# Linear-attention recurrence: engine assignment of the k·v and q·state products, in-place scan, three-slot rotation, resident PSUM operand and scatter spacing

A Trainium2 kernel in raw Bass, reviewed for correctness before it was run.

## The reference

~~~python
import numpy as np
import jax
import jax.numpy as jnp
def _softmax(x, axis=-1):
    return jax.nn.softmax(x, axis=axis)
def _gelu(x):
    return jax.nn.gelu(x, approximate=True)
def _silu(x):
    return jax.nn.silu(x)
def _sigmoid(x):
    return jax.nn.sigmoid(x)
def _layernorm(x, axis=-1, eps=1e-05):
    m = jnp.mean(x, axis=axis, keepdims=True)
    v = jnp.var(x, axis=axis, keepdims=True)
    return (x - m) / jnp.sqrt(v + eps)
def _scatter_add(tgt, idx, src, axis=0):
    return tgt.at[idx].add(src)
def _segment_sum(src, seg, n):
    return jax.ops.segment_sum(src, seg, n)
kernel_name = 'mk_recurrent_d1_jaxref_r8_0e30f8'
def setup_inputs(seed: int=0):
    np.random.seed(seed)
    _w = jnp.asarray
    def _L0_attn_setup():
        import jax, jax.numpy as jnp
        import numpy as np
        D_MODEL = 256
        N_HEAD = 16
        MLP_HIDDEN = 704
        NORMALIZER = 16.0
        def rmsnorm(x, w, eps=1e-05):
            return x * jax.lax.rsqrt(jnp.mean(x * x, axis=-1, keepdims=True) + eps) * w
        def _reference_tuple_inner(x, Wq, Wk, Wkg1, Wkg2, bkg2, Wv, Wg, bg, Wo, ln1_w, ln2_w, W1, W3, W2):
            B, L, d = x.shape
            H = N_HEAD
            hd = d // H
            kd = d // 2 // H
            scaling = (d // H) ** (-0.5)
            xn = rmsnorm(x, ln1_w)
            q = xn @ Wq
            k = xn @ Wk * scaling
            gk = jax.nn.log_sigmoid(xn @ Wkg1 @ Wkg2 + bkg2) / NORMALIZER
            v = xn @ Wv
            g = xn @ Wg + bg
            split = lambda t, dh: t.reshape(B, L, H, dh).transpose(1, 0, 2, 3)
            qh, kh, gh = (split(q, kd), split(k, kd), split(gk, kd))
            vh = split(v, hd)
            S0 = jnp.zeros((B, H, kd, hd), x.dtype)
            def step(S, inp):
                qt, kt, vt, gt = inp
                S = S * jnp.exp(gt)[..., None] + kt[..., None] * vt[..., None, :]
                ot = jnp.einsum('bhk,bhkd->bhd', qt, S)
                return (S, ot)
            Sf, o = jax.lax.scan(step, S0, (qh, kh, vh, gh))
            mu = jnp.mean(o, axis=-1, keepdims=True)
            var = jnp.var(o, axis=-1, keepdims=True)
            o = (o - mu) * jax.lax.rsqrt(var + 1e-05)
            o = o.transpose(1, 0, 2, 3).reshape(B, L, d)
            o = jax.nn.silu(g) * o
            x = x + o @ Wo
            xn2 = rmsnorm(x, ln2_w)
            x = x + jax.nn.silu(xn2 @ W1) * (xn2 @ W3) @ W2
            return (x, Sf)
        key = jax.random.key(seed)
        d, B, L, Hd = (D_MODEL, 2, 512, MLP_HIDDEN)
        ks = jax.random.split(key, 12)
        w = lambda k, shape, s=0.02: jax.random.normal(k, shape, jnp.float32) * s
        return {'x': jax.random.normal(ks[0], (B, L, d), jnp.float32), 'Wq': w(ks[1], (d, d // 2)), 'Wk': w(ks[2], (d, d // 2)), 'Wkg1': w(ks[3], (d, 16)), 'Wkg2': w(ks[4], (16, d // 2)), 'bkg2': jnp.zeros((d // 2,), jnp.float32), 'Wv': w(ks[5], (d, d)), 'Wg': w(ks[6], (d, d)), 'bg': jnp.zeros((d,), jnp.float32), 'Wo': w(ks[7], (d, d)), 'ln1_w': jnp.ones((d,), jnp.float32), 'ln2_w': jnp.ones((d,), jnp.float32), 'W1': w(ks[8], (d, Hd)), 'W3': w(ks[9], (d, Hd)), 'W2': w(ks[10], (Hd, d))}
    _L0_attn_in = _L0_attn_setup()
    def _L0_ffn_setup():
        import jax, jax.numpy as jnp
        import numpy as np
        TOP_K = 4
        NUM_EXPERTS = 16
        key = jax.random.key(seed)
        ks = jax.random.split(key, 6)
        B, S, H, I, E = (2, 128, 256, 224, NUM_EXPERTS)
        return {'x': jax.random.normal(ks[0], (B, S, H), dtype=jnp.float32), 'router_w': jax.random.normal(ks[1], (E, H), dtype=jnp.float32) * 0.02, 'expert_bias': jnp.zeros((E,), dtype=jnp.float32), 'gate_proj': jax.random.normal(ks[2], (E, H, I), dtype=jnp.float32) * 0.02, 'up_proj': jax.random.normal(ks[3], (E, H, I), dtype=jnp.float32) * 0.02, 'down_proj': jax.random.normal(ks[4], (E, I, H), dtype=jnp.float32) * 0.02}
    _L0_ffn_in = _L0_ffn_setup()
    _d = {'L0_attn_x': _L0_attn_in['x'], 'L0_attn_Wq': _L0_attn_in['Wq'], 'L0_attn_Wk': _L0_attn_in['Wk'], 'L0_attn_Wkg1': _L0_attn_in['Wkg1'], 'L0_attn_Wkg2': _L0_attn_in['Wkg2'], 'L0_attn_bkg2': _L0_attn_in['bkg2'], 'L0_attn_Wv': _L0_attn_in['Wv'], 'L0_attn_Wg': _L0_attn_in['Wg'], 'L0_attn_bg': _L0_attn_in['bg'], 'L0_attn_Wo': _L0_attn_in['Wo'], 'L0_attn_ln1_w': _L0_attn_in['ln1_w'], 'L0_attn_ln2_w': _L0_attn_in['ln2_w'], 'L0_attn_W1': _L0_attn_in['W1'], 'L0_attn_W3': _L0_attn_in['W3'], 'L0_attn_W2': _L0_attn_in['W2'], 'L0_ffn_router_w': _L0_ffn_in['router_w'], 'L0_ffn_expert_bias': _L0_ffn_in['expert_bias'], 'L0_ffn_gate_proj': _L0_ffn_in['gate_proj'], 'L0_ffn_up_proj': _L0_ffn_in['up_proj'], 'L0_ffn_down_proj': _L0_ffn_in['down_proj']}
    _x0 = _d['L0_attn_x']
    _d['L0_attn_x'] = jax.random.normal(jax.random.fold_in(jax.random.key(seed), 1), (4, 512, 256), dtype=_x0.dtype)
    del _x0
    return _d
def reference(L0_attn_x, L0_attn_Wq, L0_attn_Wk, L0_attn_Wkg1, L0_attn_Wkg2, L0_attn_bkg2, L0_attn_Wv, L0_attn_Wg, L0_attn_bg, L0_attn_Wo, L0_attn_ln1_w, L0_attn_ln2_w, L0_attn_W1, L0_attn_W3, L0_attn_W2, L0_ffn_router_w, L0_ffn_expert_bias, L0_ffn_gate_proj, L0_ffn_up_proj, L0_ffn_down_proj):
    def _L0_attn_ref(x, Wq, Wk, Wkg1, Wkg2, bkg2, Wv, Wg, bg, Wo, ln1_w, ln2_w, W1, W3, W2):
        import jax, jax.numpy as jnp
        import numpy as np
        D_MODEL = 256
        N_HEAD = 16
        MLP_HIDDEN = 704
        NORMALIZER = 16.0
        def rmsnorm(x, w, eps=1e-05):
            return x * jax.lax.rsqrt(jnp.mean(x * x, axis=-1, keepdims=True) + eps) * w
        def _reference_tuple_inner(x, Wq, Wk, Wkg1, Wkg2, bkg2, Wv, Wg, bg, Wo, ln1_w, ln2_w, W1, W3, W2):
            B, L, d = x.shape
            H = N_HEAD
            hd = d // H
            kd = d // 2 // H
            scaling = (d // H) ** (-0.5)
            xn = rmsnorm(x, ln1_w)
            q = xn @ Wq
            k = xn @ Wk * scaling
            gk = jax.nn.log_sigmoid(xn @ Wkg1 @ Wkg2 + bkg2) / NORMALIZER
            v = xn @ Wv
            g = xn @ Wg + bg
            split = lambda t, dh: t.reshape(B, L, H, dh).transpose(1, 0, 2, 3)
            qh, kh, gh = (split(q, kd), split(k, kd), split(gk, kd))
            vh = split(v, hd)
            S0 = jnp.zeros((B, H, kd, hd), x.dtype)
            def step(S, inp):
                qt, kt, vt, gt = inp
                S = S * jnp.exp(gt)[..., None] + kt[..., None] * vt[..., None, :]
                ot = jnp.einsum('bhk,bhkd->bhd', qt, S)
                return (S, ot)
            Sf, o = jax.lax.scan(step, S0, (qh, kh, vh, gh))
            mu = jnp.mean(o, axis=-1, keepdims=True)
            var = jnp.var(o, axis=-1, keepdims=True)
            o = (o - mu) * jax.lax.rsqrt(var + 1e-05)
            o = o.transpose(1, 0, 2, 3).reshape(B, L, d)
            o = jax.nn.silu(g) * o
            x = x + o @ Wo
            xn2 = rmsnorm(x, ln2_w)
            x = x + jax.nn.silu(xn2 @ W1) * (xn2 @ W3) @ W2
            return (x, Sf)
        return _reference_tuple_inner(x, Wq, Wk, Wkg1, Wkg2, bkg2, Wv, Wg, bg, Wo, ln1_w, ln2_w, W1, W3, W2)[0]
    def _L0_ffn_ref(x, router_w, expert_bias, gate_proj, up_proj, down_proj):
        import jax, jax.numpy as jnp
        import numpy as np
        TOP_K = 4
        NUM_EXPERTS = 16
        logits = jnp.einsum('bsh,eh->bse', x, router_w) + expert_bias
        scores = jax.nn.softmax(logits, axis=-1)
        top_w, top_idx = jax.lax.top_k(scores, TOP_K)
        top_w = top_w / jnp.sum(top_w, axis=-1, keepdims=True)
        g = jnp.einsum('bsh,khe->bske', x, gate_proj)
        u = jnp.einsum('bsh,khe->bske', x, up_proj)
        act = jax.nn.silu(g) * u
        out = jnp.einsum('bske,keh->bskh', act, down_proj)
        sel = jnp.take_along_axis(out, top_idx[..., None], axis=2)
        return jnp.sum(sel * top_w[..., None], axis=2)
    x = L0_attn_x
    xn = _layernorm(x, axis=-1)
    s = _L0_attn_ref(xn, L0_attn_Wq, L0_attn_Wk, L0_attn_Wkg1, L0_attn_Wkg2, L0_attn_bkg2, L0_attn_Wv, L0_attn_Wg, L0_attn_bg, L0_attn_Wo, L0_attn_ln1_w, L0_attn_ln2_w, L0_attn_W1, L0_attn_W3, L0_attn_W2)
    g = _silu(_L0_ffn_ref(xn, L0_ffn_router_w, L0_ffn_expert_bias, L0_ffn_gate_proj, L0_ffn_up_proj, L0_ffn_down_proj))
    x = x + s * g
    return x
_drawn_inputs = setup_inputs
def setup_inputs(seed=0):
    import zlib
    import numpy as np
    out = dict(_drawn_inputs(seed))
    spreads = {'L0_attn_bkg2': (0.0, 0.8),
     'L0_attn_bg': (0.0, 0.8),
     'L0_attn_ln1_w': (1.0, 0.6),
     'L0_attn_ln2_w': (1.0, 0.6),
     'L0_ffn_expert_bias': (0.0, 0.8)}
    factors = {'L0_attn_Wq': 8.0,
     'L0_attn_Wk': 8.0,
     'L0_attn_Wkg1': 8.0,
     'L0_attn_Wkg2': 8.0,
     'L0_attn_Wv': 8.0,
     'L0_attn_Wg': 8.0,
     'L0_attn_Wo': 8.0,
     'L0_attn_W1': 8.0,
     'L0_attn_W3': 8.0,
     'L0_attn_W2': 8.0,
     'L0_ffn_router_w': 8.0,
     'L0_ffn_gate_proj': 8.0,
     'L0_ffn_up_proj': 8.0,
     'L0_ffn_down_proj': 8.0}
    for name, (base, spread) in spreads.items():
        noise = np.random.default_rng([zlib.crc32(name.encode()), seed]).standard_normal(out[name].shape)
        drawn = base * np.exp(spread * noise) if base else spread * noise
        out[name] = jnp.asarray(drawn.astype(out[name].dtype))
    for name, factor in factors.items():
        out[name] = (out[name] * factor).astype(out[name].dtype)
    return out
~~~

## The kernel before

This version passed the check below.

Parts that the change does not touch are left out, as marked.

~~~python
from contextlib import ExitStack
import concourse.bass as bass
from concourse import mybir
F32 = mybir.dt.float32
F32R = mybir.dt.float32r
F16 = mybir.dt.float16
I32 = mybir.dt.int32
U32 = mybir.dt.uint32
ALU = mybir.AluOpType
ACT = mybir.ActivationFunctionType
AX = mybir.AxisListType
P = 128
EPS = 1e-5
RSQRT_MAGIC = 0x5F3759DF
NEG_HALF_MAGIC = RSQRT_MAGIC - 0x400000 + 0x40000000
NEWTON = 3
def sem_chain(eng, sem, base, per=0, it=0, between=None):
    count = [base]
    def step(ins):
        if ins is None:
            return count[0]
        count[0] += 1
# ... lines 23 to 28 left out
def build_block(nc, x, Wq, Wk, Wkg1, Wkg2, bkg2, Wv, Wg, bg, Wo, ln1_w, ln2_w, W1, W3, W2,
                router_w, expert_bias, gate_proj, up_proj, down_proj, out):
    B, L, D = x.shape
    T = B * L
    NT = T // P
    TPB = L // P
    KC = D // P
    E, _, I = gate_proj.shape
    F = W1.shape[1]
    QK = Wq.shape[1]
    R = Wkg1.shape[1]
    H = 16
    KD = QK // H
    HD = D // H
    DH = HD // KC
    KS = float(HD) ** -0.5
    NORMALIZER = 16.0
    TOP = 4
    SLOT_TILES = -(-(T * TOP // P + E - 1) // 4) * 4
    SLOTS = SLOT_TILES * P
    USED_TILES = (T * TOP + E * (P - 1)) // P
    assert USED_TILES == SLOT_TILES - 1
    PAIR = 2
    FILL_ROWS = 2 * PAIR * P
    FILLS = SLOTS // FILL_ROWS
    assert FILLS * FILL_ROWS == SLOTS and T % P == 0
    ROW = D + 2 + E
    SCALE_C, TOKEN_C, WEIGHT_C = D, D + 1, D + 2
    HK = I // 2
    IC = 2
    assert QK == P and D == 2 * P and B * H * KD * HD == 4 * P * HD and L == 512
    QC, KCOL, ZC, VC, GC = 0, QK, 2 * QK, 3 * QK, 3 * QK + D
    WA = 3 * QK + 2 * D
    FT = [(c * P, min(P, F - c * P)) for c in range((F + P - 1) // P)]
    NF = len(FT)
    FULL = F // P * P
    REST = F - FULL
    assert 2 * REST == P
    HP = [slice(0, P)] * (NF - 1) + [slice(REST, P)]
    xr = x.rearrange("b l d -> (b l) d").rearrange("(t p) d -> p t d", p=P)
    outr = out.rearrange("b l d -> (b l) d").rearrange("(t p) d -> p t d", p=P)
    v_dram = nc.dram_tensor("v_scratch", (B, HD, H, L), F32, kind="Internal").ap()
    rows_dram = nc.dram_tensor("rows_scratch", (SLOTS, ROW), F32, kind="Internal").ap()
    y_dram = [nc.dram_tensor(f"y_scratch{i}", (T + P, D), F32, kind="Internal").ap() for i in range(2)]
    with ExitStack() as ctx:
        def sem(name):
            return ctx.enter_context(nc.semaphore(name))
        def sb(name, shape, dt, scope=ctx):
            return scope.enter_context(nc.sbuf_tensor(name, shape, dt))
# ... lines 78 to 108 left out
        shift = sb("shift", [P, 2, NT], F32)
        ctmp = sb("ctmp", [P, NT], F32)
        lg = sb("lg", [P, NT, E], F32)
        w13_raw = sb("w13_raw", [P, KC, 2 * F], F32)
        att = ExitStack()
        q_sb = sb("q_sb", [P, T], F32, att)
        k_sb = sb("k_sb", [P, T], F32, att)
        a_sb = sb("a_sb", [P, T], F32, att)
        vrep = sb("vrep", [P, 2, 2, L], F32, att)
        kv = sb("kv", [P, 2, 2, L], F32, att)
        st = sb("st", [P, 2, 2, L], F32, att)
        qs = sb("qs", [P, 2, 2, L], F32, att)
        sb("fill1", [P, KC * 2 * I], F32, att)
        g_sb = sb("g_sb", [P, KC, T], F32, att)
        wo = sb("wo", [P, KC, D], F32, att)
        w13 = sb("w13", [P, 2, KC, 2 * F], F16, att)
        w2 = sb("w2", [P, NF, D], F32, att)
        pre = ExitStack()
        w_a = sb("w_a", [P, 2, KC, WA], F16, pre)
        rw = sb("rw", [P, 2, KC, E], F16, pre)
        pre1 = ExitStack()
# ... lines 130 to 169 left out
        pre2.close()
        sq = sb("sq", [P, TPB, D], F32, att)
        gs = sb("gs", [P, KC, L], F32, att)
        on = sb("on", [P, TPB, D], F32, att)
        an2 = sb("an2", [P, TPB, D], F32, att)
        ghead = [sb(f"ghead{i}", [P, TPB * H], F32, att) for i in range(3)]
        grow = [sb(f"grow{i}", [P, TPB], F32, att) for i in range(4)]
        att.close()
        UN = 16
        w_gu_f = sb("w_gu", [P, E + 1, KC * 2 * I], F32)
        w_gu = w_gu_f[:, :, :].bitcast(F16).rearrange("p e (a c n) -> p e a c n", a=2, c=KC)
        gu_raw = w_gu_f[:, :, :].rearrange("p e (c n) -> p e c n", c=KC)
        X = sb("X", [P, UN, ROW], F32)
# ... lines 183 to 188 left out
        xback_f = sb("xback", [P, NT, D], F32)
        wd = sb("wd", [HK, E, IC, D], F32)
        sum_f = w_gu_f[:, :, :].rearrange("p e n -> p (e n)")
        turn_ps = ctx.enter_context(nc.psum_tensor("turn_ps", [P, 2, 512], F32))
        mm_ps = ctx.enter_context(nc.psum_tensor("mm_ps", [P, 4, 512], F32))
        sum_ps = ctx.enter_context(nc.psum_tensor("sum_ps", [P, 2, 512], F32))
        PS = T0, T1 = [turn_ps[:, i, :] for i in range(2)]
        M = [mm_ps[:, i, :] for i in range(4)]
        O0, O1 = [sum_ps[:, i, :] for i in range(2)]
        K_BANK, A_BANK = M[3], O1
        SUM_BANKS = [T0, T1] + M + [O0, O1]
        NBANK = 3
        s = {n: sem(n) for n in """
            const_pool const_dve x_in0 x_in1 x_in2 x_in3 wqk_in wv_in wg_in wz_in ln1_in bz_in bg_in late_in stats ln_chain ln_ready
            an_ready anhi_ready anlo_ready xn_ready wk1_t wk1_copied wz_ready rw_t wprep_act wprep_dve w13_in
            wo_in w2_in zero_fill tp_ready proj_ready evac_act evac_dve z_ready zs_ready
            a_ready dve_chain pool_chain act_chain exp_ready m16_ready cum_ready route_ready own_ready own_turned ex_in
            scatter zero_slot zero_row bz_neg wv_mean wv_ready dve_max vt_ready vt_out0 vt_out1 prep_done vr_in0 vr_in1
            k_bank a_bank kv_ready st_ready qs_ready gla_used oT_evac pool_turn act_turn tpo_ready sq_ready
            head_dve on_ready tpb_ready gs_ready og_ready wo_ready xb_ready ms_ready
            row_dve row_rstd an2_ready tpn_ready an2hi_ready an2lo_ready gu_ready sg_ready hf_ready w2_ready xc_ready y_zero ew_ready ewh_ready wd_in xt_ready xh_ready xe_ready eg_ready sl_ready
            hm_ready ht_ready he_ready dn_ready ye_ready y_out0 y_out1 y_slots act_turn3 xr_in ysum_ready
            silu_ready tile_chain tiles_named fin_mul out_ready out_done""".split()}
        y_out = [s["y_out0"], s["y_out1"]]
        x_in = [sem(f"row_in{i}") for i in range(UN)]
        raw_in = [sem(f"raw_in{i}") for i in range(E // 2)]
        vr_in = [s["vr_in0"], s["vr_in1"]]
        vt_out = [s["vt_out0"], s["vt_out1"]]
        def rsqrt_seed(step, r, v, magic=RSQRT_MAGIC):
# ... lines 218 to 229 left out
        WK1p = M[0][0:R, 0:KC * P].rearrange("p (c n) -> p c n", c=KC)
        RWp = O0[:, 0:KC * E].rearrange("p (c n) -> p c n", c=KC)
        Zp = M[3][:, 0:KC * QK].rearrange("p (c n) -> p c n", c=KC)
        def hk_view(ap, from_hk):
# ... lines 234 to 240 left out
        def dh_raw(c, col):
            return wa_raw[:, c, col:col + D].rearrange("p (h d) -> p d h", d=HD)
        V0_OUT, V1_OUT, Z_OUT, K_OUT, LG_OUT, Q_OUT, G0_OUT, G1_OUT = range(8)
        LOW_PARTS = {V0_OUT: 2 * KC, V1_OUT: 2 * KC, Z_OUT: 3 * KC, K_OUT: 3 * KC, LG_OUT: 3 * KC + 1, Q_OUT: 4 * KC + 1,
                     G0_OUT: 5 * KC + 1, G1_OUT: 5 * KC + 1}
        OUTS = 8
        COLS = {Z_OUT: ZC, K_OUT: KCOL, V0_OUT: VC, V1_OUT: VC + P, Q_OUT: QC, G0_OUT: GC, G1_OUT: GC + P}
        ACT_NTH = {Z_OUT: 1, K_OUT: 2, Q_OUT: 3, G0_OUT: 4, G1_OUT: 5}
        DVE_NTH = {LG_OUT: 1}
        bank_of = lambda p, i: M[(p * OUTS + i) % NBANK]
        STEP_ENDS = [4, 7, 10, 13, 16, 19, 22, 24]
        def outs_at(u):
            return [(1 + m // OUTS, m % OUTS) for m in range(STEP_ENDS[u - 1] if u else 0, STEP_ENDS[u])]
        def turned_before(p, i):
            return p + 1 if i == G0_OUT and p < B - 1 else None
        def triple(pe, out_ap, pairs):
            for n, (lhsT, rhs) in enumerate(pairs):
                last = nc.tensor.matmul(out_ap, lhsT, rhs, start=(n == 0), stop=(n == len(pairs) - 1))
            return last
        U = HD // 2
        SCATTER_FROM = 5
        HEAD_STEPS = 4 + 3 * NEWTON
        SCATTERS = (2, 3, 4, 2, 3, 4, 3, 3)
        FIRST_SCATTERS = (2, 1, 3)
        TOK = lambda b: bass.ds(b * L, L)
        TILES = lambda b, i=0, n=TPB: bass.ds(b * TPB + i, n)
        pair_bc = lambda ap: ap.rearrange("p (a l) -> p a l", a=1).to_broadcast((P, 2, L))
        QUARTER = P // 4
        PER = QUARTER // H
        def value_dim(u, j):
            n = 2 * u + j
            return n // DH * DH + n % 4 * PER + n % DH // 4
# ... lines 273 to 283 left out
        GROUPS = SLOT_TILES // UN
        assert GROUPS * UN == SLOT_TILES
        LAST_U = UN - 2
        def expert(eng, t):
            return eng.value_load(tile_expert[0:1, bass.ds(t, 1)], min_val=0, max_val=E - 1)
        PIECES = NT // 2
        TPP = NT // PIECES
# ... lines 291 to 300 left out
        def _(sp):
# ... lines 302 to 337 left out
            def load_values(b, u):
                if u % 4 == 0:
                    sp.wait_ge(vt_out[u // 4], 16 * (b + 2))
                if b > 0 or u >= 2:
                    sp.wait_ge(s["kv_ready"], b * U + (u + 1))
                for j in range(2):
                    src = v_dram[bass.ds(b, 1), value_dim(u, j)].rearrange("b h l -> (b h) l")
                    sp.dma_start(vrep[:, u % 2, j, :], bass.AP(tensor=src.tensor, offset=src.offset,
                                                               ap=[[0, KD], [L, H], [1, L]])).then_inc(vr_in[u % 2], 16)
            for c in range(2):
                store_values(0, c)
# ... lines 349 to 363 left out
            for b in range(1, B):
                for u in range(2 if b == 1 else 0, U):
                    load_values(b, u)
                    fill_rows(2)
            sp.wait_ge(s["gla_used"], U * B + 2)
            sp.wait_ge(s["y_zero"], 16 * U)
            def load_gate_up(e):
# ... lines 371 to 412 left out
        def _(pool):
# ... lines 414 to 419 left out
            for m in (ident, ident16):
                step(nc.gpsimd.memset(m[:, :], 0.0))
                step(nc.gpsimd.affine_select(out=m[:, :], in_=m[:, :], compare_op=ALU.not_equal, fill=1.0, base=0,
                                             pattern=[[-1, P]], channel_multiplier=1))
            step(nc.gpsimd.memset(ones16[:, :], 1.0))
            step(nc.gpsimd.affine_select(out=before16[:, :], in_=ones16[:, :], compare_op=ALU.is_gt, fill=0.0, base=0,
                                         pattern=[[1, P]], channel_multiplier=-1))
            step(nc.gpsimd.iota(head_i[:, :], pattern=[[-1, H]], base=H, channel_multiplier=1))
            step(nc.gpsimd.memset(sumk[:, :], 0.0))
            step(nc.gpsimd.memset(restart[:, :, :], 1.0))
            step(nc.gpsimd.memset(restart[:, :, 0:1], 0.0))
            step(nc.gpsimd.memset(one_e[:, :], 1.0))
            step(nc.gpsimd.iota(steps128[:, :, :], pattern=[[0, E], [P, NT]], base=0, channel_multiplier=0,
                                allow_small_or_imprecise_dtypes=True))
            nc.gpsimd.iota(tile_no[:, :], pattern=[[0, 1]], base=0, channel_multiplier=1,
                           allow_small_or_imprecise_dtypes=True).then_inc(s["const_pool"], 1)
            def normed_rows(t):
                nc.gpsimd.tensor_scalar(rows[:, t, 0:D], xn[:, t, :], rsq[:, 1, t:t + 1], shift[:, 1, t:t + 1], ALU.mult,
                                        ALU.add).then_inc(s["an_ready"], 1)
            def decay_sum(p):
                pool.wait_ge(s["z_ready"], p + 1)
                nc.gpsimd.tensor_tensor(zr[:, :], zr[:, :], ze[:, :], ALU.add).then_inc(s["zs_ready"], 1)
            pool.wait_ge(s["ln_ready"], 1)
            for t in range(TPB):
                normed_rows(t)
            decay_sum(0)
            pool.wait_ge(s["ln_ready"], 2)
            for t in range(TPB, 2 * TPB):
                normed_rows(t)
            def product(a, u):
                pool.wait_ge(s["st_ready"], a * 2 * U + (2 * u + 6))
                pool.wait_ge(s["gla_used"], a * U + (u + 1))
                pool.sem_inc(s["pool_turn"], 1)
                nc.gpsimd.tensor_tensor(qs[:, u % 2, :, :], st[:, u % 2, :, :], pair_bc(q_sb[:, TOK(a)]),
                                        ALU.mult).then_inc(s["qs_ready"], 1)
            def mlp_weights(c, part):
                raw = w13_raw[:, c, :]
                if part == 0:
                    step(nc.gpsimd.tensor_scalar(raw, raw, ln2[:, c:c + 1], 1.0, ALU.mult, ALU.mult))
                if part == 1:
                    step(nc.gpsimd.tensor_scalar(w13[:, 0, c, :], raw, 1.0, 1.0, ALU.mult, ALU.mult))
                if part == 2:
                    step(nc.gpsimd.tensor_tensor(w13[:, 1, c, :], raw, w13[:, 0, c, :], ALU.subtract))
            pool.sem_inc(s["qs_ready"], 2)
            pool.wait_ge(s["evac_act"], ACT_NTH[Q_OUT])
            pool.wait_ge(s["w13_in"], 64)
            pool.wait_ge(s["late_in"], 32)
            for u in range(U):
                for p, i in outs_at(u):
                    if i == Z_OUT:
                        decay_sum(p)
                product(0, u)
                if u == 0:
                    pool.wait_ge(s["ln_ready"], 3)
                if u < 2:
                    for t in range((u + 2) * TPB, (u + 3) * TPB):
                        normed_rows(t)
                else:
                    mlp_weights((u - 2) // 3, (u - 2) % 3)
            pool.sem_inc(s["prep_done"], 1)
            scatters = iter([(t, j) for t in range(NT) for j in range(TOP)])
            def scatter(n):
                for _, (t, j) in zip(range(n), scatters):
                    nc.gpsimd.indirect_dma_start(
                        rows_dram, bass.IndirectOffsetOnAxis(ap=slot_u[:, t, j:j + 1], axis=0),
                        rows[:, t, :], None).then_inc(s["scatter"], 16)
            def step_fn(a, b, c, u):
                if a is not None:
                    if u == 0:
                        pool.wait_ge(s["evac_act"], len(ACT_NTH) * a + ACT_NTH[Q_OUT])
                    if b and u == 3:
                        pool.wait_ge(s["head_dve"], (b + 1) * HEAD_STEPS)
                    if u == 6:
                        pool.wait_ge(s["row_rstd"], b + 1)
                    product(a, u)
                if b == 0 and u == SCATTER_FROM:
                    pool.wait_ge(s["route_ready"], 1)
                    pool.wait_ge(s["zero_fill"], 16 * FILLS)
                if b == 0 and u >= SCATTER_FROM:
                    scatter(FIRST_SCATTERS[u - SCATTER_FROM])
                if b:
                    scatter(SCATTERS[u])
            turns(pool, step_fn)
            pool.wait_ge(s["pool_turn"], U * B)
            pool.wait_ge(s["scatter"], 16 * NT * TOP)
            pool.sem_inc(s["y_slots"], UN)
            pool.wait_ge(s["y_zero"], 16 * U)
            def add_out(g, u):
                pool.wait_ge(s["ye_ready"], g * UN + (u + 3))
                wait(pool, y_out[u % 2], g * (16 * UN // 2) + 16 * (u // 2))
                pool.sem_inc(s["y_slots"], 1)
                nc.gpsimd.indirect_dma_start(
                    y_dram[u % 2], bass.IndirectOffsetOnAxis(ap=X[:, u, TOKEN_C:TOKEN_C + 1].bitcast(U32), axis=0),
                    y[:, u, :], None, compute_op=ALU.add).then_inc(y_out[u % 2], 16)
            for u in range(UN):
                add_out(0, u)
            with pool.Fori(1, GROUPS - 1) as g:
                for u in range(UN):
                    add_out(g, u)
# ... lines 519 to 521 left out
        def _(act):
# ... lines 523 to 542 left out
            def router_high():
                act.wait_ge(s["rw_t"], 1)
                nc.scalar.activation(rw[:, 0, :, :], RWp, ACT.Copy).then_inc(s["wprep_act"], 1)
            def gate_weights():
                act.wait_ge(s["wg_in"], 16)
# ... lines 548 to 554 left out
            def high_rows(p):
                for c in range(KC):
                    act.wait_ge(s["tp_ready"], p * KC + (c + 1))
                    if p >= 2:
                        act.wait_ge(s["proj_ready"], (p - 1) * OUTS)
                    nc.scalar.activation(anT[:, p % 2, 0, c, :], PS[c], ACT.Copy).then_inc(s["anhi_ready"], 1)
            def decay(p):
                act.wait_ge(s["zs_ready"], p + 1)
                nc.scalar.activation(A_BANK if p == 0 else a_sb[:, TOK(p)], zr[:, :], ACT.Exp,
                                     scale=-1.0 / NORMALIZER).then_inc(s["a_bank"] if p == 0 else s["a_ready"], 1)
            def take_out(p, i):
                if i == LG_OUT:
# ... lines 567 to 570 left out
                if i in (V0_OUT, V1_OUT):
                    c = i - V0_OUT
                    act.wait_ge(vt_out[c], 16 * (p + 1))
                    nc.scalar.activation(vt[:, c, :], bank_of(p, i), ACT.Copy).then_inc(s["vt_ready"], 1)
                if i == Z_OUT:
                    nc.scalar.activation(zr[:, :], bank_of(p, i), ACT.Relu, scale=-1.0, bias=bz_neg[:, 0:1])
                    nc.scalar.activation(ze[:, :], bank_of(p, i), ACT.Abs, bias=bz[:, 0:1]).then_inc(s["evac_act"], 1)
                    act.wait_ge(s["evac_act"], len(ACT_NTH) * p + 1)
                    nc.scalar.activation(ze[:, :], ze[:, :], ACT.Exp, scale=-1.0).then_inc(s["act_chain"], 1)
                    act.wait_ge(s["act_chain"], p + 1)
                    nc.scalar.activation(ze[:, :], ze[:, :], ACT.Ln, bias=1.0).then_inc(s["z_ready"], 1)
                if i == K_OUT and p == 0:
                    nc.scalar.activation(K_BANK, bank_of(p, i), ACT.Copy).then_inc(s["evac_act"], 1)
                    act.sem_inc(s["k_bank"], 1)
                if i == K_OUT and p > 0:
                    nc.scalar.activation(k_sb[:, TOK(p)], bank_of(p, i), ACT.Copy).then_inc(s["evac_act"], 1)
                if i == Q_OUT:
                    nc.scalar.activation(q_sb[:, TOK(p)], bank_of(p, i), ACT.Copy).then_inc(s["evac_act"], 1)
                if i in (G0_OUT, G1_OUT):
                    c = i - G0_OUT
                    nc.scalar.activation(g_sb[:, c, TOK(p)], bank_of(p, i), ACT.Identity,
                                         bias=bgT[:, c:c + 1]).then_inc(s["evac_act"], 1)
            def fill_bank(bank, src, a, ready):
                nc.scalar.activation(bank, src[:, TOK(a)], ACT.Copy).then_inc(s[ready], 1)
            def value_half(a, half):
                act.wait_ge(s["gla_used"], a * U + (2 + (8 if half else 4)))
                wait(act, s["tpo_ready"], a * 2)
                nc.scalar.activation(oT[:, half, :], O0, ACT.Copy).then_inc(s["oT_evac"], 1)
            act.sem_inc(s["oT_evac"], 2)
            high_rows(0)
            router_high()
# ... lines 602 to 609 left out
            for u in range(U):
# ... lines 611 to 614 left out
                for t in (2 * u, 2 * u + 1):
                    act.wait_ge(s["an_ready"], t + 1)
                    nc.scalar.activation(xn[:, t, :], xn[:, t, :], ACT.Identity, scale=rsq[:, 0, t:t + 1],
                                         bias=shift[:, 0, t:t + 1]).then_inc(s["xn_ready"], 1)
                if u == 4:
                    value_half(0, 0)
            act.wait_ge(s["evac_act"], len(ACT_NTH) * B)
            act.wait_ge(s["a_ready"], B - 1)
            def next_banks(a):
                act.wait_ge(s["kv_ready"], (a + 1) * U + 2)
                fill_bank(K_BANK, k_sb, a + 1, "k_bank")
                act.wait_ge(s["st_ready"], (a + 1) * 2 * U + 4)
                fill_bank(A_BANK, a_sb, a + 1, "a_bank")
            next_banks(0)
            value_half(0, 1)
            act.wait_ge(s["ex_in"], 1)
            nc.scalar.activation(ex[:, :, :], prod[:, :, :], ACT.Exp).then_inc(s["exp_ready"], 1)
            act.wait_ge(s["exp_ready"], 1)
            nc.scalar.preload_act_table(ACT.Silu)
            act.sem_inc(s["xh_ready"], 2)
            def rows_high(g, u):
                act.wait_ge(s["xt_ready"], g * UN + (u + 1))
                if not (isinstance(g, int) and g == 0 and u < 2):
                    act.wait_ge(s["eg_ready"], g * UN + (u + 1))
                nc.scalar.activation(xT[:, u % 2, 0, :, :].rearrange("p c n -> p (c n)"), PS[u % 2][:, 0:KC * P],
                                     ACT.Copy).then_inc(s["xh_ready"], 1)
            def gate_silu(c, m):
                act.wait_ge(s["gu_ready"], c * 2 * NF + (2 * m + 1))
                act.wait_ge(s["hf_ready"], c * NF + (m + 1))
                nc.scalar.activation(sg[HP[m], m % 2, :], M[2 * m % NBANK][0:FT[m][1], :], ACT.Silu).then_inc(s["sg_ready"], 1)
            def step_fn(a, b, c, u):
# ... lines 646 to 650 left out
                if b is not None:
                    if u == 0:
                        wait(act, s["on_ready"], b * 2)
                        for i in range(2):
                            act.wait_ge(s["tpo_ready"], b * 2 + (i + 1))
                            nc.scalar.activation(
                                sq[:, 2 * i:2 * i + 2, :].rearrange("p t (h d) -> p t d h", d=HD),
                                PS[i].rearrange("p (t d h) -> p t d h", t=2, d=HD), ACT.Square).then_inc(s["sq_ready"], 1)
                    if u == 2:
                        wait(act, s["wo_ready"], b * 2)
                        act.sem_inc(s["act_turn"], 1)
                        nc.scalar.activation(gs[:, :, :], g_sb[:, :, TOK(b)], ACT.Silu).then_inc(s["gs_ready"], 1)
                    if u == 6:
                        for t in range(TPB):
# ... lines 665 to 669 left out
                    if u == 7:
                        act.wait_ge(s["row_rstd"], b + 1)
                        wait(act, s["tpn_ready"], b * KC)
                        act.sem_inc(s["act_turn"], 1)
# ... lines 674 to 678 left out
                if b is not None and u == 7:
                    for i in range(KC):
                        act.wait_ge(s["tpn_ready"], b * KC + (i + 1))
                        if i == 0:
                            wait(act, s["gu_ready"], b * 2 * NF)
                        nc.scalar.activation(an2T[:, 0, i, :], PS[i], ACT.Copy).then_inc(s["an2hi_ready"], 1)
                if a is not None and u in (4, 7):
                    value_half(a, int(u == 7))
# ... lines 687 to 689 left out
                for e in experts_at(c, u):
                    act.wait_ge(raw_in[e // 2], 64)
                    wait(act, s["ew_ready"], e)
                    nc.scalar.activation(w_gu[:, e, 0, :, :], gu_raw[:, e + 1, :, :], ACT.Copy).then_inc(s["ewh_ready"], 1)
            turns(act, step_fn)
            act.wait_ge(s["act_turn"], 4 * B)
            attention_over(act)
            act.sem_inc(s["he_ready"], 2)
# ... lines 698 to 704 left out
            def tile_rest(g, u):
# ... lines 706 to 708 left out
                nc.scalar.activation(hT[:, u % 2, :, :], M[2 + u % 2][0:HK, 0:IC * P].rearrange("p (i n) -> p i n", i=IC),
                                     ACT.Copy).then_inc(s["he_ready"], 1)
            def tile_out(g, u):
                t = g * UN
# ... lines 713 to 742 left out
        def _(dve):
# ... lines 744 to 809 left out
            def take_out(p, i):
# ... lines 811 to 813 left out
                if i == LG_OUT:
                    ts = slice(p * TPB, (p + 1) * TPB)
                    nc.vector.tensor_tensor(lg[:, ts, :], bank_of(p, i)[:, 0:TPB * E].rearrange("p (t e) -> p t e", e=E),
                                            rows[:, ts, SCALE_C:SCALE_C + 1].to_broadcast((P, TPB, E)),
                                            ALU.mult).then_inc(s["evac_dve"], 1)
# ... lines 819 to 829 left out
            dve.wait_ge(s["const_pool"], 1)
            step(nc.vector.tensor_scalar(head_m[:, :], head_i[:, :], H - 1, None, ALU.bitwise_and))
            nc.vector.tensor_scalar(sumk[:, P - H:P], head_m[:, :], 0.0, KS, ALU.is_equal, ALU.mult).then_inc(s["const_dve"], 1)
            dve.wait_ge(s["zero_slot"], 1)
            nc.vector.tensor_scalar(zero_token.bitcast(I32), zero_token.bitcast(I32), P - 1, T, ALU.bitwise_and,
                                    ALU.bitwise_or).then_inc(s["zero_row"], 1)
            statistics(1)
            scales(TPB, 2 * TPB, 3 * TPB)
            low_rows(1)
            dve.sem_inc(s["kv_ready"], 2)
            dve.sem_inc(s["st_ready"], 4)
            def recurrence(a, u):
                r = u % 2
                dve.wait_ge(vr_in[r], a * 16 * U + 32 * (u // 2 + 1))
                dve.wait_ge(s["st_ready"], a * 2 * U + (2 * u + 2))
                if u == 0:
                    dve.wait_ge(s["k_bank"], a + 1)
                nc.vector.tensor_tensor(kv[:, r, :, :], vrep[:, r, :, :], pair_bc(K_BANK),
                                        ALU.mult).then_inc(s["kv_ready"], 1)
                yield
                dve.wait_ge(s["kv_ready"], a * U + (u + 3))
                dve.wait_ge(s["qs_ready"], a * U + (u + 1))
                if u == 0:
                    dve.wait_ge(s["a_bank"], a + 1)
                for j in range(2):
                    nc.vector.tensor_tensor_scan(st[:, r, j, :], A_BANK, kv[:, r, j, :], 0.0,
                                                 ALU.mult, ALU.add).then_inc(s["st_ready"], 1)
                    if j == 0:
                        yield
            FIRST = U
            BETWEEN_SCANS = (6, 4, 3, 20)
            BESIDE = len(BETWEEN_SCANS)
            for u in range(FIRST):
                for _ in recurrence(0, u):
                    pass
                if u == 0:
                    row_scales(TPB, 2 * TPB)
                    statistics(2)
                    statistics(3)
                if u == 1:
                    scales(2 * TPB, NT, 6 * TPB)
                    row_scales(2 * TPB, NT)
                for p, i in outs_at(u):
                    if turned_before(p, i):
                        low_rows(turned_before(p, i))
                    take_out(p, i)
            def recurrences_beside_routing():
                for u, operations in enumerate(BETWEEN_SCANS):
                    rec = recurrence(1, u)
                    for _ in range(2):
                        next(rec)
                    for _ in range(operations):
                        yield
                    for _ in rec:
                        pass
            beside = recurrences_beside_routing()
            step = sem_chain(dve, s["dve_chain"], step(None), between=lambda: next(beside, None))
            next(beside)
            dve.wait_ge(s["proj_ready"], OUTS * B)
            dve.wait_ge(s["evac_dve"], len(DVE_NTH) * B)
            step(nc.vector.tensor_tensor(lg[:, :, :], lg[:, :, :],
                                         eb[:, :].rearrange("p (a e) -> p a e", a=1).to_broadcast((P, NT, E)), ALU.add))
            for t in range(NT):
                nc.vector.max(m8[:, t, :], lg[:, t, :]).then_inc(s["dve_max"], 1)
# ... lines 894 to 915 left out
            CUM = M[0][:, 0:NT * E].rearrange("p (t e) -> p t e", e=E)
            TOT = M[0][:, NT * E:2 * NT * E].rearrange("p (t e) -> p e t", e=E)
# ... lines 918 to 968 left out
            AHEAD = {0: (0, 1), 1: (2,), 2: (3,), 3: ()}
# ... lines 970 to 974 left out
            def step_fn(a, b, c, u):
# ... lines 976 to 989 left out
                if b is not None:
                    if u == 2:
                        chain = sem_chain(dve, s["head_dve"], 0, HEAD_STEPS, b)
                        dve.wait_ge(s["sq_ready"], b * 2 + 2)
                        chain(nc.vector.tensor_reduce(ghead[0][:, :], sq[:, :, :].rearrange("p t (h d) -> p (t h) d", d=HD),
                                                      AX.X, ALU.add))
# ... lines 996 to 1010 left out
                    if u == 6:
# ... lines 1012 to 1015 left out
                        rsqrt_newton_neg(chain, grow[1][:, :], grow[0][:, :], grow[2][:, :])\
                            .then_inc(s["row_rstd"], 1)
                    if u == 7:
                        for i in range(KC):
# ... lines 1020 to 1064 left out
        def _(pe):
# ... lines 1066 to 1087 left out
            def project(p, i):
# ... lines 1089 to 1092 left out
                q, before = divmod(p * OUTS + i - NBANK, OUTS)
                if q >= 0 and before in ACT_NTH:
                    pe.wait_ge(s["evac_act"], len(ACT_NTH) * q + ACT_NTH[before])
                if q >= 0 and before in DVE_NTH:
                    pe.wait_ge(s["evac_dve"], len(DVE_NTH) * q + DVE_NTH[before])
                if q >= 0 and before in (V0_OUT, V1_OUT):
                    pe.wait_ge(s["vt_ready"], 2 * q + (before - V0_OUT + 1))
                if i == LG_OUT:
                    for t in range(TPB):
                        last = triple(pe, bank_of(p, i)[:, t * E:(t + 1) * E],
                                      [(anT[:, p % 2, hl, c, t * P:(t + 1) * P], rw[:, wl, c, :])
                                       for c in range(KC) for hl, wl in ((0, 0), (0, 1), (1, 0))])
                else:
                    col = COLS[i]
                    last = triple(pe, bank_of(p, i),
                                  [(w_a[:, wl, c, col:col + P], anT[:, p % 2, hl, c, :])
                                   for c in range(KC) for hl, wl in ((0, 0), (0, 1), (1, 0))])
                last.then_inc(s["proj_ready"], 1)
            def read_out(a, u):
                pe.wait_ge(s["qs_ready"], a * U + (u + 3))
                if u % 4 == 0:
                    pe.wait_ge(s["oT_evac"], a * 2 + (u // 4 + 2))
                for j in range(2):
                    dd = value_dim(u, j) % DH
                    rows_at, off = dd // PER * QUARTER, P - H - dd % PER * H
                    last = nc.tensor.matmul(O0[rows_at:rows_at + QUARTER, :], sumk[:, off:off + QUARTER], qs[:, u % 2, j, :],
                                            start=(dd % PER == 0), stop=(dd % PER == PER - 1), tile_position=(0, rows_at))
                last.then_inc(s["gla_used"], 1)
            turn_rows(0)
            for i in range(OUTS):
                project(0, i)
            turn_rows(1)
            pe.wait_ge(s["const_dve"], 1)
            for u in range(U):
                for p, i in outs_at(u):
# ... lines 1128 to 1133 left out
            def transpose_rows(g, u):
                pe.wait_ge(x_in[u], 16 * (g + 1))
                pe.wait_ge(s["xe_ready"], g * UN + (u + 1))
                for n in range(KC):
                    last = nc.tensor.transpose(PS[u % 2][:, n * P:(n + 1) * P], X[:, u, n * P:(n + 1) * P], ident[:, :])
                last.then_inc(s["xt_ready"], 1)
            def w2_products(c, u):
# ... lines 1141 to 1167 left out
            def step_fn(a, b, c, u):
                if a == 1 and u == 2:
                    pe.wait_ge(s["m16_ready"], 1)
                    pe.wait_ge(s["evac_act"], len(ACT_NTH) * B)
                    sel = M16[:, :, :].rearrange("p t e -> p (t e)")
                    nc.tensor.matmul(M[0][:, 0:NT * E], before16[:, :], sel, start=True, stop=True)
                    nc.tensor.matmul(M[0][:, NT * E:2 * NT * E], ones16[:, :], sel, start=True, stop=True).then_inc(s["cum_ready"], 1)
                if c is not None and u < NF:
                    gate_up_mlp(c, u)
                if a is not None and u > 0:
                    read_out(a, u - 1)
                if b is not None:
                    if u == 0:
                        wait(pe, s["an2lo_ready"], b * KC)
                        for i in range(2):
                            for n in range(4):
                                t, kc = 2 * i + n // 2, n % 2
                                pe.wait_ge(s["oT_evac"], b * 2 + (kc + 3))
                                last = nc.tensor.transpose(PS[i][:, n * P:(n + 1) * P], oT[:, kc, t * P:(t + 1) * P], ident[:, :])
                            last.then_inc(s["tpo_ready"], 1)
                    if b == B - 1 and u == 1:
                        pe.wait_ge(s["own_ready"], 1)
                        nc.tensor.transpose(M[3][0:1, 0:P], own[:, 0:1], ident[:, :]).then_inc(s["own_turned"], 1)
                    if u == 4:
                        pe.wait_ge(s["on_ready"], b * 2 + 2)
# ... lines 1193 to 1278 left out
_INS = [f"L0_attn_{n}" for n in ("x", "Wq", "Wk", "Wkg1", "Wkg2", "bkg2", "Wv", "Wg", "bg", "Wo", "ln1_w", "ln2_w",
                                 "W1", "W3", "W2")] + \
       [f"L0_ffn_{n}" for n in ("router_w", "expert_bias", "gate_proj", "up_proj", "down_proj")]
_OUTS = [((4, 512, 256), "float32")]
def kernel(**inputs):
# ... lines 1284 to 1289 left out
    for name in _INS:
        a = _np.ascontiguousarray(inputs[name])
        arrays[f"in_{name}_dram"] = a
        args.append(nc.dram_tensor(f"in_{name}_dram", a.shape, _mybir.dt.from_np(a.dtype), kind="ExternalInput").ap())
    for i, (shape, dtype) in enumerate(_OUTS):
        dt = _mybir.dt.from_np(_np.dtype(dtype))
        args.append(nc.dram_tensor(f"out_{i}_dram", shape, dt, kind="ExternalOutput").ap())
# ... lines 1297 to 1300 left out
~~~

## The change

The change swaps the two elementwise products around the decay scan. GpSimd now forms k·v from SBUF operands and runs two steps ahead, while VectorE scans in place in `kv` and multiplies the state by q. Q replaces K as the operand kept in PSUM bank `M[3]`, `st` disappears, and `kv` and `qs` rotate through three slots in the same total SBUF. The semaphore offsets, the bank refill, the interleaving with routing and the spread of scatters are adjusted so that Pool stays ahead and VectorE no longer waits for a Pool round trip after each scan.

~~~diff
--- before.py
+++ after.py
@@ -114,11 +114,10 @@
         q_sb = sb("q_sb", [P, T], F32, att)
         k_sb = sb("k_sb", [P, T], F32, att)
         a_sb = sb("a_sb", [P, T], F32, att)
         vrep = sb("vrep", [P, 2, 2, L], F32, att)
-        kv = sb("kv", [P, 2, 2, L], F32, att)
-        st = sb("st", [P, 2, 2, L], F32, att)
-        qs = sb("qs", [P, 2, 2, L], F32, att)
+        kv = sb("kv", [P, 3, 2, L], F32, att)
+        qs = sb("qs", [P, 3, 2, L], F32, att)
         sb("fill1", [P, KC * 2 * I], F32, att)
         g_sb = sb("g_sb", [P, KC, T], F32, att)
         wo = sb("wo", [P, KC, D], F32, att)
         w13 = sb("w13", [P, 2, KC, 2 * F], F16, att)
@@ -194,18 +193,18 @@
         sum_ps = ctx.enter_context(nc.psum_tensor("sum_ps", [P, 2, 512], F32))
         PS = T0, T1 = [turn_ps[:, i, :] for i in range(2)]
         M = [mm_ps[:, i, :] for i in range(4)]
         O0, O1 = [sum_ps[:, i, :] for i in range(2)]
-        K_BANK, A_BANK = M[3], O1
+        Q_BANK, A_BANK = M[3], O1
         SUM_BANKS = [T0, T1] + M + [O0, O1]
         NBANK = 3
         s = {n: sem(n) for n in """
             const_pool const_dve x_in0 x_in1 x_in2 x_in3 wqk_in wv_in wg_in wz_in ln1_in bz_in bg_in late_in stats ln_chain ln_ready
             an_ready anhi_ready anlo_ready xn_ready wk1_t wk1_copied wz_ready rw_t wprep_act wprep_dve w13_in
             wo_in w2_in zero_fill tp_ready proj_ready evac_act evac_dve z_ready zs_ready
             a_ready dve_chain pool_chain act_chain exp_ready m16_ready cum_ready route_ready own_ready own_turned ex_in
             scatter zero_slot zero_row bz_neg wv_mean wv_ready dve_max vt_ready vt_out0 vt_out1 prep_done vr_in0 vr_in1
-            k_bank a_bank kv_ready st_ready qs_ready gla_used oT_evac pool_turn act_turn tpo_ready sq_ready
+            q_bank a_bank kv_ready st_ready qs_ready gla_used oT_evac pool_turn act_turn tpo_ready sq_ready
             head_dve on_ready tpb_ready gs_ready og_ready wo_ready xb_ready ms_ready
             row_dve row_rstd an2_ready tpn_ready an2hi_ready an2lo_ready gu_ready sg_ready hf_ready w2_ready xc_ready y_zero ew_ready ewh_ready wd_in xt_ready xh_ready xe_ready eg_ready sl_ready
             hm_ready ht_ready he_ready dn_ready ye_ready y_out0 y_out1 y_slots act_turn3 xr_in ysum_ready
             silu_ready tile_chain tiles_named fin_mul out_ready out_done""".split()}
@@ -259,9 +258,9 @@
             return last
         U = HD // 2
         SCATTER_FROM = 5
         HEAD_STEPS = 4 + 3 * NEWTON
-        SCATTERS = (2, 3, 4, 2, 3, 4, 3, 3)
+        SCATTERS = (3, 3, 3, 3, 3, 3, 3, 3)
         FIRST_SCATTERS = (2, 1, 3)
         TOK = lambda b: bass.ds(b * L, L)
         TILES = lambda b, i=0, n=TPB: bass.ds(b * TPB + i, n)
         pair_bc = lambda ap: ap.rearrange("p (a l) -> p a l", a=1).to_broadcast((P, 2, L))
@@ -445,31 +444,38 @@
             decay_sum(0)
             pool.wait_ge(s["ln_ready"], 2)
             for t in range(TPB, 2 * TPB):
                 normed_rows(t)
-            def product(a, u):
-                pool.wait_ge(s["st_ready"], a * 2 * U + (2 * u + 6))
-                pool.wait_ge(s["gla_used"], a * U + (u + 1))
+            def product(n):
+                a, u = divmod(n, U)
+                if u == 0:
+                    pool.wait_ge(s["evac_act"], len(ACT_NTH) * a + ACT_NTH[K_OUT])
+                pool.wait_ge(vr_in[u % 2], a * 16 * U + 32 * (u // 2 + 1))
+                if n > 1:
+                    pool.wait_ge(s["st_ready"], 2 * (n - 2) + 5)
+                if n > 2:
+                    pool.wait_ge(s["qs_ready"], n - 2)
                 pool.sem_inc(s["pool_turn"], 1)
-                nc.gpsimd.tensor_tensor(qs[:, u % 2, :, :], st[:, u % 2, :, :], pair_bc(q_sb[:, TOK(a)]),
-                                        ALU.mult).then_inc(s["qs_ready"], 1)
+                nc.gpsimd.tensor_tensor(kv[:, n % 3, :, :], vrep[:, u % 2, :, :], pair_bc(k_sb[:, TOK(a)]),
+                                        ALU.mult).then_inc(s["kv_ready"], 1)
             def mlp_weights(c, part):
                 raw = w13_raw[:, c, :]
                 if part == 0:
                     step(nc.gpsimd.tensor_scalar(raw, raw, ln2[:, c:c + 1], 1.0, ALU.mult, ALU.mult))
                 if part == 1:
                     step(nc.gpsimd.tensor_scalar(w13[:, 0, c, :], raw, 1.0, 1.0, ALU.mult, ALU.mult))
                 if part == 2:
                     step(nc.gpsimd.tensor_tensor(w13[:, 1, c, :], raw, w13[:, 0, c, :], ALU.subtract))
-            pool.sem_inc(s["qs_ready"], 2)
-            pool.wait_ge(s["evac_act"], ACT_NTH[Q_OUT])
+            pool.sem_inc(s["kv_ready"], 2)
+            for n in range(2):
+                product(n)
             pool.wait_ge(s["w13_in"], 64)
             pool.wait_ge(s["late_in"], 32)
             for u in range(U):
+                product(u + 2)
                 for p, i in outs_at(u):
                     if i == Z_OUT:
                         decay_sum(p)
-                product(0, u)
                 if u == 0:
                     pool.wait_ge(s["ln_ready"], 3)
                 if u < 2:
                     for t in range((u + 2) * TPB, (u + 3) * TPB):
@@ -484,15 +490,10 @@
                         rows_dram, bass.IndirectOffsetOnAxis(ap=slot_u[:, t, j:j + 1], axis=0),
                         rows[:, t, :], None).then_inc(s["scatter"], 16)
             def step_fn(a, b, c, u):
                 if a is not None:
-                    if u == 0:
-                        pool.wait_ge(s["evac_act"], len(ACT_NTH) * a + ACT_NTH[Q_OUT])
-                    if b and u == 3:
-                        pool.wait_ge(s["head_dve"], (b + 1) * HEAD_STEPS)
-                    if u == 6:
-                        pool.wait_ge(s["row_rstd"], b + 1)
-                    product(a, u)
+                    if a * U + u + 2 < B * U:
+                        product(a * U + u + 2)
                 if b == 0 and u == SCATTER_FROM:
                     pool.wait_ge(s["route_ready"], 1)
                     pool.wait_ge(s["zero_fill"], 16 * FILLS)
                 if b == 0 and u >= SCATTER_FROM:
@@ -578,14 +579,13 @@
                     act.wait_ge(s["evac_act"], len(ACT_NTH) * p + 1)
                     nc.scalar.activation(ze[:, :], ze[:, :], ACT.Exp, scale=-1.0).then_inc(s["act_chain"], 1)
                     act.wait_ge(s["act_chain"], p + 1)
                     nc.scalar.activation(ze[:, :], ze[:, :], ACT.Ln, bias=1.0).then_inc(s["z_ready"], 1)
-                if i == K_OUT and p == 0:
-                    nc.scalar.activation(K_BANK, bank_of(p, i), ACT.Copy).then_inc(s["evac_act"], 1)
-                    act.sem_inc(s["k_bank"], 1)
-                if i == K_OUT and p > 0:
+                if i == K_OUT:
                     nc.scalar.activation(k_sb[:, TOK(p)], bank_of(p, i), ACT.Copy).then_inc(s["evac_act"], 1)
-                if i == Q_OUT:
+                if i == Q_OUT and p == 0:
+                    nc.scalar.activation(Q_BANK, bank_of(p, i), ACT.Copy).then_inc(s["evac_act"], 1)
+                if i == Q_OUT and p > 0:
                     nc.scalar.activation(q_sb[:, TOK(p)], bank_of(p, i), ACT.Copy).then_inc(s["evac_act"], 1)
                 if i in (G0_OUT, G1_OUT):
                     c = i - G0_OUT
                     nc.scalar.activation(g_sb[:, c, TOK(p)], bank_of(p, i), ACT.Identity,
@@ -620,12 +620,12 @@
                     value_half(0, 0)
             act.wait_ge(s["evac_act"], len(ACT_NTH) * B)
             act.wait_ge(s["a_ready"], B - 1)
             def next_banks(a):
-                act.wait_ge(s["kv_ready"], (a + 1) * U + 2)
-                fill_bank(K_BANK, k_sb, a + 1, "k_bank")
                 act.wait_ge(s["st_ready"], (a + 1) * 2 * U + 4)
                 fill_bank(A_BANK, a_sb, a + 1, "a_bank")
+                act.wait_ge(s["qs_ready"], (a + 1) * U)
+                fill_bank(Q_BANK, q_sb, a + 1, "q_bank")
             next_banks(0)
             value_half(0, 1)
             act.wait_ge(s["ex_in"], 1)
             nc.scalar.activation(ex[:, :, :], prod[:, :, :], ACT.Exp).then_inc(s["exp_ready"], 1)
@@ -835,31 +835,31 @@
                                     ALU.bitwise_or).then_inc(s["zero_row"], 1)
             statistics(1)
             scales(TPB, 2 * TPB, 3 * TPB)
             low_rows(1)
-            dve.sem_inc(s["kv_ready"], 2)
             dve.sem_inc(s["st_ready"], 4)
             def recurrence(a, u):
-                r = u % 2
-                dve.wait_ge(vr_in[r], a * 16 * U + 32 * (u // 2 + 1))
-                dve.wait_ge(s["st_ready"], a * 2 * U + (2 * u + 2))
-                if u == 0:
-                    dve.wait_ge(s["k_bank"], a + 1)
-                nc.vector.tensor_tensor(kv[:, r, :, :], vrep[:, r, :, :], pair_bc(K_BANK),
-                                        ALU.mult).then_inc(s["kv_ready"], 1)
-                yield
-                dve.wait_ge(s["kv_ready"], a * U + (u + 3))
-                dve.wait_ge(s["qs_ready"], a * U + (u + 1))
+                n = a * U + u
+                dve.wait_ge(s["kv_ready"], n + 3)
                 if u == 0:
                     dve.wait_ge(s["a_bank"], a + 1)
                 for j in range(2):
-                    nc.vector.tensor_tensor_scan(st[:, r, j, :], A_BANK, kv[:, r, j, :], 0.0,
+                    nc.vector.tensor_tensor_scan(kv[:, n % 3, j, :], A_BANK, kv[:, n % 3, j, :], 0.0,
                                                  ALU.mult, ALU.add).then_inc(s["st_ready"], 1)
                     if j == 0:
                         yield
+                dve.wait_ge(s["st_ready"], 2 * n + 6)
+                if n > 2:
+                    dve.wait_ge(s["gla_used"], n)
+                if u == 0 and a == 0:
+                    dve.wait_ge(s["evac_act"], ACT_NTH[Q_OUT])
+                if u == 0 and a > 0:
+                    dve.wait_ge(s["q_bank"], a)
+                nc.vector.tensor_tensor(qs[:, n % 3, :, :], kv[:, n % 3, :, :], pair_bc(Q_BANK),
+                                        ALU.mult).then_inc(s["qs_ready"], 1)
             FIRST = U
-            BETWEEN_SCANS = (6, 4, 3, 20)
-            BESIDE = len(BETWEEN_SCANS)
+            BETWEEN_RECURRENCES = (6, 4, 3, 20)
+            BESIDE = len(BETWEEN_RECURRENCES)
             for u in range(FIRST):
                 for _ in recurrence(0, u):
                     pass
                 if u == 0:
@@ -873,16 +873,13 @@
                     if turned_before(p, i):
                         low_rows(turned_before(p, i))
                     take_out(p, i)
             def recurrences_beside_routing():
-                for u, operations in enumerate(BETWEEN_SCANS):
-                    rec = recurrence(1, u)
-                    for _ in range(2):
-                        next(rec)
+                for u, operations in enumerate(BETWEEN_RECURRENCES):
+                    for _ in recurrence(1, u):
+                        pass
                     for _ in range(operations):
                         yield
-                    for _ in rec:
-                        pass
             beside = recurrences_beside_routing()
             step = sem_chain(dve, s["dve_chain"], step(None), between=lambda: next(beside, None))
             next(beside)
             dve.wait_ge(s["proj_ready"], OUTS * B)
@@ -1108,15 +1105,15 @@
                                   [(w_a[:, wl, c, col:col + P], anT[:, p % 2, hl, c, :])
                                    for c in range(KC) for hl, wl in ((0, 0), (0, 1), (1, 0))])
                 last.then_inc(s["proj_ready"], 1)
             def read_out(a, u):
-                pe.wait_ge(s["qs_ready"], a * U + (u + 3))
+                pe.wait_ge(s["qs_ready"], a * U + (u + 1))
                 if u % 4 == 0:
                     pe.wait_ge(s["oT_evac"], a * 2 + (u // 4 + 2))
                 for j in range(2):
                     dd = value_dim(u, j) % DH
                     rows_at, off = dd // PER * QUARTER, P - H - dd % PER * H
-                    last = nc.tensor.matmul(O0[rows_at:rows_at + QUARTER, :], sumk[:, off:off + QUARTER], qs[:, u % 2, j, :],
+                    last = nc.tensor.matmul(O0[rows_at:rows_at + QUARTER, :], sumk[:, off:off + QUARTER], qs[:, (a * U + u) % 3, j, :],
                                             start=(dd % PER == 0), stop=(dd % PER == PER - 1), tile_position=(0, rows_at))
                 last.then_inc(s["gla_used"], 1)
             turn_rows(0)
             for i in range(OUTS):
~~~

## The check

The check is the build for the chip, then a run in the instruction-level simulator with its race detector on. The run must end, and the outputs must be finite and agree with the reference within bounds. The ways it can end:

A. it passes
B. a data race: two accesses to the same memory (SBUF, PSUM or DRAM) that nothing orders, a PSUM bank conflict among them
C. a semaphore race: a wait that different increments can meet, or an increment or clear that is not ordered with a wait and can change what the wait sees
D. deadlock or hang: instructions wait on each other for ever, whether the build finds the cycle, the simulator stops, or the run times out
E. NaN or inf turns up in an output or on the way
F. wrong values: finite, but they differ from the reference by more than the check allows
G. a read of memory that was never written or still holds another tile's data, or an access out of bounds
H. the build refuses the kernel: no space, an operand or instruction that the hardware rules do not allow, or a check of the builder such as low-precision accumulation
I. the chip stops the program with an error

## The review, before the run

Numbers used: U=8, B=4, n=a·8+u, so n runs from 0 to 31.

**`kv` slots.** Pool writes slot n%3, DVE scans it in place, and DVE then reads it for `qs`.
- Pool seeds `kv_ready` with 2, so product n leaves n+3. DVE waits `kv_ready >= n + 3`, which is exact.
- The slot's last reader is the q product n-3, which leaves `qs_ready` at n-2. Pool waits for n-2, and the old seed of 2 on `qs_ready` is gone. The `st_ready` wait in `product` sets the pace.
- After both scans `st_ready` is 4+2(n+1)=2n+6, which is what DVE waits for before reading the states. This same-engine read after write is covered.
- The scan's output and second input are the same access pattern, so each element is read before it is replaced. Only `A_BANK` is in PSUM.

**`qs` slots.** The old waits (`U * B + 2`, and n+1 for a two-slot ring) show a seed of 2 on `gla_used`. Read-out n-3 therefore leaves n, matching `dve.wait_ge(s["gla_used"], n)`. PE waits `qs_ready >= n+1` and indexes `(a * U + u) % 3`. Both are correct.

**`vrep`.** SP reloads after `kv_ready >= n+1`, which means product n-2 is finished. `vr_in` counts 32 per load, four loads per parity per block, and this is unchanged.

**`Q_BANK` = `M[3]`.**
- Block 0 is guarded by `evac_act >= 3`, and block a by `q_bank >= a`. There is no increment for block 0, so the count agrees.
- ACT refills after `qs_ready >= (a+1)*U`. `q_sb` was completed before that by the `evac_act` wait of 5·B.
- Zp's use of the bank precedes Q even more clearly than it preceded K. The later `own` transpose into `M[3]` follows PE's own wait for the last q product.
- `A_BANK` is refilled only after all scans of its block.

**Counts.** Pool issues 2 products, then 8, then 8+8+6, which is 32 and equals the `pool_turn` total. Scatters are 6+24+24+10=64, and the new `SCATTERS` still sums to 24.

**Memory.** `kv`+`st`+`qs` took 3·2048 words and now take 2·3072. The fill and everything behind it keep their offsets, and the 17·896 words of `w_gu` still end with `fill1`. SP's wait on the last `gla_used` covers, transitively, the Pool reads of `k_sb` and `vrep` and the ACT reads of `q_sb`.

**Deadlock, the least certain place.** DVE recurrence n now waits for read-out n-3. Before, the scan depended on read-out n-4 through Pool.
- First phase: DVE at u needs read-out u-3. If PE lags by one step, that comes at the end of its iteration u-2, which needs from DVE only work it has already issued. Pool's `decay_sum` now follows product u+2, which needs only the first scan of u.
- Beside routing: recurrence (1,3) needs read-out (1,0), which PE runs at u=1. PE blocks on `m16_ready` only at u=2, so no cycle forms. `value_half(0, 1)` comes before ACT's `ex_in` wait, so `oT_evac` reaches 4.
- Turns: recurrence (a,7) needs read-out (a,4), PE step 5, which follows PE's `on_ready` wait and `value_half(a, 0)`. DVE has done the head work by then if `AHEAD` means one recurrence early in steps 0 to 2. Recurrence (a,3) at step 2 needs only PE step 1.
- Not visible: the recurrence calls in DVE's `step_fn`, the point where ACT calls `next_banks`, and SP's order of loads against `w13_in` and `prep_done`. Hidden code that steps the generator by hand would also notice the missing yield.

**Engine rules.** GpSimd touches only SBUF. The q product has one PSUM input, and the Trainium skill's PSUM page allows VectorE at most one tensor input there.

**Numerics.** The arithmetic is the same fp32 on other engines. The removed `head_dve` and `row_rstd` waits on Pool guarded no Pool data; `rows` and the slots are covered by `route_ready`.

Chances: A 0.86, B 0.03, C 0.01, D 0.06, E 0.005, F 0.015, G 0.005, H 0.01, I 0.005.
Forecast: A.

## The result

The version passed the check. It also gave the right result on a Trainium2 chip.

## Why

No earlier try and no run with a part left out is shown. The pass and the right result on the chip are the evidence, and the code supplies the reasons. Every slip below is not run. Here n = a·8+u, from 0 to 31.

**`kv`, three slots.** Pool writes slot n%3, and the slot's last reader is the q product of n-3. That product leaves `qs_ready` at n-2, which is what `pool.wait_ge(s["qs_ready"], n - 2)` asks for. The arithmetic holds because the old seed, `pool.sem_inc(s["qs_ready"], 2)`, is gone. With the seed kept, the wait would be met two products early and would not vouch for the q product of n-3. What remained would be Pool's `st_ready` wait for the first scan of n-2, which VectorE issues after that q product. With two slots and the same wait, product n would land on slot n-2, whose q product may not have run.

**From product to scan.** The seed of `kv_ready` moved from VectorE to Pool together with the product, so one engine still makes all its increments. Product n leaves n+3, and `dve.wait_ge(s["kv_ready"], n + 3)` is exact. SP's unchanged wait, `b * U + (u + 1)`, now means that product n-2 has finished reading the `vrep` slot.

**From scan to q product.** Both run on VectorE. `st_ready` starts at 4 and stands at 2n+6 after both scans of n, the value VectorE waits for. The Trainium skill's page "VectorE: DVE Perf Modes" says program order alone does not make such a read safe, so this line is needed. With 2n+5 the wait would cover only the first of the two scans.

**`qs`, three slots.** `gla_used` carries a seed of 2, as SP's `U * B + 2` shows. Read-out n-3 leaves n, which VectorE waits for. PE's wait became n+1 when the seed went, and its index became `(a * U + u) % 3`. The old index `u % 2` would have read a wrong slot, first at n=2.

**`Q_BANK`.** ACT refills `M[3]` after `qs_ready >= (a+1)*U`, when every q product of block a is done. VectorE waits for `q_bank` at a, because block 0 is covered by `evac_act` and adds nothing to `q_bank`. PE later transposes `own` into the same bank at u=1 of the last head turn. At u=0 of that turn it waits for `oT_evac` up to 10. That count needs the last `value_half`, which needs `gla_used` at 34, hence read-out 31 and the q product of 31.

**Memory.** `kv` and `qs` take 6144 words per partition, as the three old buffers did. With `q_sb`, `k_sb`, `a_sb`, `vrep` and the fill this makes 15232, exactly the 17·896 of `w_gu`. SP's wait on `gla_used` precedes those loads. Through it, Pool's reads of `k_sb` and ACT's reads of `q_sb` and `a_sb` are finished.

**Waiting order.** Beside the routing, VectorE's recurrence (1,3) waits for `gla_used` at 11, so for read-out (1,0). PE issues that at u=1 of the a=1 turn, before its `m16_ready` wait at u=2. Read-out (1,0) needs `oT_evac` at 4, and ACT reaches `value_half(0, 1)` before its `ex_in` wait. The old scan (1,3) needed only read-out (0,7), so this margin shrank by one. A wait of n+1, right for two slots, would need read-out (1,1), which PE issues after the `m16_ready` wait. If `M16` is finished after recurrence (1,3) in VectorE's order, that would be a cycle.

**Not settled.** VectorE's calls to `recurrence` in the turns, ACT's later calls to `next_banks` and SP's early loads stand in left-out lines. That they fit is known from the pass and the chip result, not from the code shown. No timing is shown.

## On a chip

A simulator pass leaves open whether the in-place scan and the dependent same-engine reads behave alike on silicon; the Trainium skill's page "VectorE: DVE Perf Modes" reports stale reads on trn2 where no semaphore stands between two such operations. This code waits on `st_ready` there, and the reported chip run gave the right result. Nothing shown says how many runs or inputs that covers.

## The review in hindsight

The forecast was right. The deciding step was counting the seeds: with the seed removed from `qs_ready` and moved to Pool for `kv_ready`, it matched n-2, n+3, 2n+6 and n against the last reader or writer of each slot.

It also found the place where the margin had shrunk, the dependence of recurrence n on read-out n-3, and closed the case beside the routing by placing read-out (1,0) before PE's `m16_ready` wait.

Two steps were thinner than they read. "The later `own` transpose into `M[3]` follows PE's own wait for the last q product" is right but quotes no line. The visible chain runs through `pe.wait_ge(s["oT_evac"], b * 2 + (kc + 3))` and `value_half`. The claim that the in-place scan reads each element before it is replaced was stated without a source; the passing run carries it. The case of the turns was left conditional on `AHEAD`, which was fair, since the calls are in left-out lines.

## What to carry to other kernels

When a product moves to another engine and a ring changes depth, recompute every wait from the semaphore's seed and the slot's last reader, and change seed, wait and index together. When one engine waits on a nearer step of another, list the waits that stand before the awaited instruction on its engine. When buffers that share memory with a later tensor are merged, add up the words and check that the later writer's wait covers the new readers. Keep a semaphore wait between a VectorE write and a dependent VectorE read.
